# A change to a kernel

A Trainium2 kernel in raw Bass. Each change is traced through the code before it is run; then its result is given, and at the end why.

## The inputs

From the reference program:

~~~python
kernel_name = 'mk_gnn_preln_d2_gnn_r64_c79a39'
~~~

The reference program's inputs, by name, type and shape:

~~~text
x: float32 [100000, 128]
src: int32 [25000]
dst: int32 [25000]
edge_attr_128: float32 [25000, 128]
edge_attr_32: float32 [25000, 32]
edge_weight: float32 [25000]
L0_gnn_Wk: float32 [128, 128]
L0_gnn_Wq: float32 [128, 128]
L0_gnn_Wv: float32 [128, 128]
L0_gnn_W_dis: float32 [1, 8]
L0_gnn_W_beta: float32 [384, 1]
L0_gnn_ln1_g: float32 [128]
L0_gnn_ln1_b: float32 [128]
L0_gnn_W_ff1: float32 [128, 256]
L0_gnn_W_ff2: float32 [256, 128]
L1_gnn_w_in: float32 [128, 64]
L1_gnn_b_in: float32 [64]
L1_gnn_w_f1: float32 [32, 64]
L1_gnn_b_f1: float32 [64]
L1_gnn_w_f2: float32 [64, 64]
L1_gnn_b_f2: float32 [64]
L1_gnn_w_o1: float32 [64, 128]
L1_gnn_b_o1: float32 [128]
L1_gnn_w_o2: float32 [128, 128]
L1_gnn_b_o2: float32 [128]
~~~

## The kernel

This version passes the check below. Parts that the changes do not touch are left out, as marked.

~~~python
import concourse.bass as bass
from concourse import mybir
from contextlib import ExitStack
F32 = mybir.dt.float32
I32 = mybir.dt.int32
ALU = mybir.AluOpType
ACT = mybir.ActivationFunctionType
P = 128
T = 4
R = P * T
U = 4
EPS = 1e-5
# ... lines 13 to 16 left out
class At:
# ... lines 18 to 20 left out
    def slot(self, n, back=0):
        return (self.m - back) % n
    def done(self, back=0):
        return self.ones(self.m - back + 1)
    def landed(self, back=0, parts=1):
        return self.sixteens((self.m - back) // self.slots + 1, parts)
    def count(self, per, j, back=0):
        return self.rounds * (self.per_round * per) + ((self.m - back) * per + j)
    def row(self, eng, per):
        if isinstance(self.rounds, int):
            return self.m * per
        return eng.snap(self.rounds * (self.per_round * per) + self.m * per)
    def row_back(self, eng, groups, per):
        if isinstance(self.rounds, int):
            return (groups - 1 - self.m) * per
        return eng.snap((groups - 1 - self.m) * per - self.rounds * (self.per_round * per))
def walk(eng, ticks, pieces, parts=(1,), a_round=U, depth=5):
    last = max(lag for _, lag, _ in pieces)
# ... lines 39 to 51 left out
    with eng.Fori(first, rounds) as q:
        counts = {}
        for kind in dict.fromkeys(kind for kind, _, _ in pieces):
# ... lines 55 to 57 left out
            ones = {c: eng.snap(q * per + c) for c in range(low, per + 2)}
            sixteens = {(c, n): eng.snap(q * (16 * n * turns) + 16 * n * c)
# ... lines 60 to 69 left out
EACH = Groups(1, U)
SPARSE = Groups(4, 2)
ROUND = 8
def after(eng, sem, value):
    if not isinstance(value, int) or value > 0:
        eng.wait_ge(sem, value)
def held(eng, passed, sem, value):
    if not isinstance(value, int):
        eng.wait_ge(sem, value)
        eng.sem_inc(passed, 1)
    elif value > 0:
        eng.wait_ge(sem, value)
def build(nc, x, attrT, fT, w_col, w_row, src_col, dst_col, next_col, src_row, dst_row,
          Wk, Wq, Wv, W_dis, W_beta, ln1_g, ln1_b, W_ff1, W_ff2,
          w_in, b_in, w_f1, b_f1, w_f2, b_f2, w_o1, b_o1, w_o2, b_o2, out):
    N, D = x.shape
    HEADS = W_dis.shape[1]
    F = W_ff1.shape[1]
    H2 = F // P
# ... lines 89 to 91 left out
    assert GROUPS == SPARSE.every * EG
# ... lines 93 to 100 left out
    with ctx:
        def sb(name, shape, dt=F32):
            return ctx.enter_context(nc.sbuf_tensor(name, shape, dt))
# ... lines 104 to 107 left out
        def sems(*names):
            return [sem(n) for n in names]
        bank = ctx.enter_context(nc.psum_tensor("bank", [P, 8, R], F32))
        class Stats:
            def __init__(self, name, n, sb):
                self.n = n
                self.bn = sb(name + "_bn", [P, 2, n, 6])
                self.dif = sb(name + "_dif", [P, 2, n])
                self.spread = sb(name + "_spread", [P, 2, n])
                self.sq = sb(name + "_sq", [P, 2, n])
                self.mean = sb(name + "_mean", [P, 2, n])
# ... lines 119 to 141 stand in the diff
                   .then_inc(self.roots, 1)
# ... lines 143 to 160 stand in the diff
        z_bias = sb("z_bias", [P, H2])
        eps_col = sb("eps_col", [P, 1])
        half_col = sb("half_col", [P, 1])
        tiny_col = sb("tiny_col", [HEADS, 1])
        wb_x = sb("wb_x", [P, D])
        wb_d = sb("wb_d", [P, D])
# ... lines 167 to 189 left out
        consts_loaded, made, sp_passed, pool_passed, pe_passed, made_too, c_dve, c_act, c_pe, zeroed, agg_zero = sems(
            "consts_loaded", "made", "sp_passed", "pool_passed", "pe_passed", "made_too", "c_dve", "c_act", "c_pe", "zeroed", "agg_zero")
# ... lines 192 to 206 left out
        def named(prefix, words):
            return sems(*(f"{prefix}_{w}" for w in words.split()))
# ... lines 209 to 211 left out
        def fsb(name, shape, dt=F32):
            sizes = dict(zip("abc", shape[1:]))
            width = 1
            for n in sizes.values():
                width *= n
            part = room[0:shape[0], taken[0]:taken[0] + width]
            taken[0] += width
            assert taken[0] <= ROOM, name
            part = part if dt == F32 else part.bitcast(dt)
            names = " ".join(sizes)
            return part.rearrange(f"p ({names}) -> p {names}", **sizes) if len(sizes) > 1 else part
# ... lines 223 to 246 left out
        f_st = Stats("f_st", 2 * T, fsb)
        f_loaded, f_got, f_xd_out, f_q_out = (ring(n, 2) for n in ("f_loaded", "f_got", "f_xd_out", "f_q_out"))
        (f_xn_done, f_tr_done, f_h_done, f_kqv_done, f_kv_done, f_flags_done, f_prod_done, f_l_done, f_pen_done,
         f_carry_done, f_max_done, f_was_done, f_args_done, f_exps_done, f_den_done, f_lden_done, f_rden_done,
         f_rlast_done, f_spread_done, f_ev_done, f_sum_done, f_q_done) = named("f", (
             "xn_done tr_done h_done kqv_done kv_done flags_done prod_done l_done pen_done carry_done max_done was_done "
             "args_done exps_done den_done lden_done rden_done rlast_done spread_done ev_done sum_done q_done"))
        TR_S = K_ = A_ = 4
        TR_D = Q_ = E_ = 5
        V_ = R_ = 6
# ... lines 257 to 263 stand in the diff
        d_rz = fsb("d_rz", [P, H2, R])
# ... lines 265 to 279 stand in the diff
                eng.wait_ge(landed, 16 * parts * ((count - 1 - k) // len(ring) + 1))
        def nxt(eng, sem, a, groups):
            if isinstance(a.rounds, int) and a.m == groups - 1:
                eng.wait_ge(sem, a.done())
            else:
                eng.wait_ge(sem, a.done(-1))
        def first_of(a):
            return isinstance(a.rounds, int) and a.m == 0
        def nodes_stored(eng):
            all_of(eng, f_q_out, EG)
            all_of(eng, f_xd_out, EG)
            all_of(eng, d_stored, GROUPS)
        def edges_over(eng):
            for done in (b_totc_done, b_out_done, b_idx_done):
                eng.wait_ge(done, EG)
        def node_rows(dram, at):
            at = min(at, N - R) if isinstance(at, int) else at
            return dram[bass.ds(at, R), :].rearrange("(p j) d -> p j d", j=T)
        def spill(dram, at):
            return dram[bass.ds(at, P), :].rearrange("p (j d) -> p j d", j=T)
        def col_of(dram, at):
            return dram[bass.ds(at, P), :]
        def tiles(b):
            return bank[:, b].rearrange("p (j d) -> p j d", j=T)
# ... lines 304 to 309 left out
        c_b = c_row[:].rearrange("p (a d) -> p a d", a=1).to_broadcast([P, T, D])
        with nc.Block() as block:
            @block.sync
            def _(sp):
                for dst, src in LOADS:
                    sp.dma_start(dst, src).then_inc(consts_loaded, 16)
# ... lines 316 to 322 left out
                def f_load(a):
                    k = a.slot(2)
                    at_p, at_r = a.row(sp, P), a.row(sp, R)
                    held(sp, sp_passed, f_l_done, a.done(2))
# ... lines 327 to 331 left out
                def f_spill_rows(a):
                    at_p = a.row(sp, P)
                    held(sp, sp_passed, f_got[a.slot(2)], a.landed(0, 2 * T))
                    sp.dma_start(spill(xd_dram, at_p), f_x[:, a.slot(2), T:]).then_inc(f_xd_out[a.slot(2)], 16)
                def f_spill_q(a):
                    at_r = a.row(sp, R)
                    held(sp, sp_passed, f_q_done, a.done())
                    sp.dma_start(q_dram[:, bass.ds(at_r, R)], f_q[:, a.slot(2)]).then_inc(f_q_out[a.slot(2)], 16)
                def d_load(a):
                    k, at = a.slot(U), a.row(sp, R)
                    held(sp, sp_passed, d_u_done, a.done(U))
                    held(sp, sp_passed, d_xc_done, a.done(U))
                    sp.dma_start(d_x[:, k], node_rows(x, at)).then_inc(d_loaded[k], 16)
                def d_store(a):
                    k, at = a.slot(U), a.row(sp, R)
# ... lines 347 to 360 stand in the diff
                pool.iota(trash_i[:], pattern=[[P, T]], base=TRASH, channel_multiplier=1).then_inc(made, 1)
                pool.wait_ge(zeroed, 1)
                pool.affine_select(out=ident[:], in_=ident[:], compare_op=ALU.not_equal, fill=1.0, base=0,
                                   pattern=[[-1, P]], channel_multiplier=1).then_inc(made, 1)
                pool.affine_select(out=upper[:], in_=upper[:], compare_op=ALU.is_gt, fill=0.0, base=0,
# ... lines 366 to 378 left out
                def f_gathers(tiles_of_rows):
                    def step(a):
                        k = a.slot(2)
                        if tiles_of_rows[0] == 0:
                            held(pool, pool_passed, f_loaded[k], a.landed(0, 5))
                            held(pool, pool_passed, f_xn_done, a.done(2))
                            held(pool, pool_passed, f_xd_out[k], a.landed(2))
                        for i in tiles_of_rows:
                            gather(pool, f_x[:, k, i], x, f_idx[:, k, i // T, i % T:i % T + 1], N - 1, f_got[k])
                    return step
                def d_base(a):
# ... lines 390 to 403 stand in the diff
                dve.memset(tiny_col[:], 1e-16)
                dve.memset(ones_col[:], 1.0)
                dve.memset(half_col[:], 0.5).then_inc(c_dve, 1)
                dve.wait_ge(consts_loaded, ALL_LOADED)
                dve.tensor_scalar(w1_g[:], w1_raw[:], g_col[:, 0:1], None, ALU.mult)
                dve.tensor_tensor(wb_he_col[:], wb_he[:, 0:1], wb_he[:, 1:2], ALU.add)
                dve.tensor_tensor(wb_row[:], wb_x[:], wb_d[:], ALU.subtract).then_inc(c_dve, 1)
                dve.wait_ge(c_act, 3)
                dve.scalar_tensor_tensor(ssp_b[:], b_o1_col[:], 0.0, ssp_ln[:], ALU.max, ALU.add).then_inc(c_dve, 1)
                dve.wait_ge(c_dve, 3)
# ... lines 414 to 419 stand in the diff
                    f_st.on_vector(dve, a, f_x[:, a.slot(2)])
                def f_normed(a):
                    s = a.slot(2)
                    f_st.wait_rstd(dve, a)
                    after(dve, f_tr_done, a.done(1))
                    for j in range(2 * T):
                        last = dve.tensor_scalar(f_xn[:, j], f_x[:, s, j], f_st.mean[:, s, j:j + 1],
                                                 f_st.rstd[:, s, j:j + 1], ALU.subtract, ALU.mult)
                    last.then_inc(f_xn_done, 1)
                def f_flags(a):
                    s = k = a.slot(2)
                    dve.wait_ge(f_loaded[k], a.landed(0, 5))
# ... lines 432 to 441 left out
                    dve.tensor_scalar(f_pen[:], f_same[:], 1.0, FAR, ALU.subtract, ALU.mult).then_inc(f_pen_done, 1)
                def f_products(a):
                    dve.wait_ge(f_kv_done, a.done())
                    after(dve, f_l_done, a.done(1))
                    dve.tensor_tensor(f_prod[:], f_kT[:], bank[:, Q_], ALU.mult).then_inc(f_prod_done, 1)
                def f_maxima(a):
# ... lines 448 to 451 left out
                    dve.tensor_tensor_scan(f_max[:, s, 1:R + 1], f_pen[:], bank[0:HEADS, L_], f_max[:, s, 0:1], ALU.add,
                                           ALU.max).then_inc(f_max_done, 1)
                    dve.tensor_tensor(f_was[:, 0:1], f_max[:, s, 0:1], f_pen[:, 0:1], ALU.add)
                    dve.wait_ge(f_max_done, a.done())
                    dve.tensor_tensor(f_was[:, 1:R], f_max[:, s, 1:R], f_pen[:, 1:R], ALU.add).then_inc(f_was_done, 1)
                    after(dve, f_exps_done, a.done(1))
                    dve.tensor_tensor(f_arg[:, 1], bank[0:HEADS, L_], f_max[:, s, 1:R + 1], ALU.subtract)
                    dve.wait_ge(f_was_done, a.done())
                    dve.tensor_tensor(f_arg[:, 0], f_was[:], f_max[:, s, 1:R + 1], ALU.subtract).then_inc(f_args_done, 1)
                def f_denominators(a):
                    s = a.slot(2)
                    dve.wait_ge(f_exps_done, a.done())
                    dve.tensor_tensor_scan(f_den[:, s], f_ae[:, 0], f_ae[:, 1], 0.0 if first_of(a) else f_den[:, 1 - s, R - 1:R],
                                           ALU.mult, ALU.add).then_inc(f_den_done, 1)
                def f_divisors(a):
                    dve.wait_ge(f_rden_done, a.done())
                    after(dve, f_spread_done, a.done(1))
                    dve.tensor_tensor(f_rlast[:], f_rden[:], f_last[:], ALU.mult).then_inc(f_rlast_done, 1)
                def f_sums(a):
# ... lines 471 to 473 left out
                    dve.tensor_tensor(f_ev[:], f_vT[:, s], bank[:, E_], ALU.mult).then_inc(f_ev_done, 1)
                    dve.wait_ge(f_ev_done, a.done())
                    after(dve, f_q_done, a.done(2))
                    dve.tensor_tensor_scan(f_sum[:, s], bank[:, A_], f_ev[:], 0.0 if first_of(a) else f_sum[:, 1 - s, R - 1:R],
                                           ALU.mult, ALU.add).then_inc(f_sum_done, 1)
                    dve.wait_ge(f_sum_done, a.done())
                    after(dve, f_q_out[s], a.landed(2))
                    dve.tensor_tensor(f_q[:, s], f_sum[:, s], bank[:, R_], ALU.mult).then_inc(f_q_done, 1)
                def d_stats(a):
                    dve.wait_ge(d_loaded[a.slot(U)], a.landed())
                    d_xst.on_vector(dve, a, d_x[:, a.slot(U)])
                def d_centred(a):
                    s, k = a.slot(2), a.slot(U)
                    d_xst.wait_mean(dve, a)
                    after(dve, d_y_done, a.done(U))
                    for j in range(T):
# ... lines 490 to 496 stand in the diff
                    for j in range(T):
                        last = dve.scalar_tensor_tensor(d_junk[:, j], d_u[:, k, j], 1.0, wb_row[:], ALU.mult, ALU.mult,
                                                        accum_out=d_dot[:, s, j:j + 1])
                    last.then_inc(d_dot_done, 1)
                def d_logits(a):
                    s = a.slot(2)
                    dve.wait_ge(d_dot_done, a.done())
                    d_xst.wait_rstd(dve, a)
                    dve.tensor_tensor(d_arg[:, s], d_dot[:, s], d_xst.rstd[:, s], ALU.mult).then_inc(d_arg_done, 1)
                def d_gates(a):
                    s = a.slot(2)
                    dve.wait_ge(d_ex_done, a.done())
                    dve.tensor_scalar(d_exp1[:, s], d_ex[:, s], 1.0, None, ALU.add).then_inc(d_exp1_done, 1)
                    dve.wait_ge(d_exp1_done, a.done())
                    dve.reciprocal(d_beta[:, s], d_exp1[:, s]).then_inc(d_beta_done, 1)
                    dve.wait_ge(d_beta_done, a.done())
                    dve.tensor_tensor(d_scale[:, s], d_beta[:, s], d_xst.rstd[:, s], ALU.mult).then_inc(d_scale_done, 1)
# ... lines 514 to 546 stand in the diff
                                   (SPARSE, 13, f_sums), (SPARSE, 11, f_divisors), (SPARSE, 7, f_flags), (SPARSE, 9, f_maxima),
                                   (SPARSE, 10, f_denominators)], (1, 5, 2 * T), ROUND)
            @block.scalar
            def _(act):
                act.preload_act_table_set("natural_log_exp_and_others")
                act.wait_ge(consts_loaded, ALL_LOADED)
# ... lines 553 to 555 left out
                act.activation(ssp_exp[:], ssp_abs[:], ACT.Exp, scale=-1.0).then_inc(c_act, 1)
                act.wait_ge(c_act, 2)
                act.activation(ssp_ln[:], ssp_exp[:], ACT.Ln, scale=0.5, bias=half_col[:, 0:1]).then_inc(c_act, 1)
                act.wait_ge(c_dve, 5)
                def f_roots(a):
                    f_st.wait_mean(act, a)
                    f_st.on_scalar(act, a)
# ... lines 563 to 572 left out
                def f_exps(a):
                    act.wait_ge(f_args_done, a.done())
                    after(act, f_spread_done, a.done(1))
                    act.activation(f_ae[:], f_arg[:], ACT.Exp).then_inc(f_exps_done, 1)
                def f_reciprocals(a):
                    act.wait_ge(f_den_done, a.done())
                    act.activation(f_lden[:], f_den[:, a.slot(2)], ACT.Ln, bias=tiny_col[:, 0:1]).then_inc(f_lden_done, 1)
                    act.wait_ge(f_lden_done, a.done())
                    after(act, f_rlast_done, a.done(1))
                    act.activation(f_rden[:], f_lden[:], ACT.Exp, scale=-1.0).then_inc(f_rden_done, 1)
                def d_exps(a):
                    s = a.slot(2)
                    act.wait_ge(d_arg_done, a.done())
                    act.activation(d_ex[:, s], d_arg[:, s], ACT.Exp, scale=-1.0).then_inc(d_ex_done, 1)
                def d_roots(a):
                    d_xst.wait_mean(act, a)
                    d_xst.on_scalar(act, a)
                def d_roots_of_w(a):
                    act.wait_ge(d_uvar_done, a.done())
                    d_ust.on_scalar(act, a, d_uvar)
                def d_transposed(a):
                    act.wait_ge(d_tr_done, a.done())
                    act.activation(d_unT[:], bank[:, D_TR], ACT.Copy).then_inc(d_unT_done, 1)
                def d_hidden(a):
                    act.wait_ge(d_z_done, a.done())
                    after(act, d_o_done, a.done(1))
                    for h in range(H2):
# ... lines 600 to 614 stand in the diff
                                   (EACH, 4, d_last_norm), (EACH, 1, d_transposed), (SPARSE, 6, f_relus),
                                   (SPARSE, 7, f_keys)], (1,), ROUND)
            @block.tensor
            def _(pe):
                pe.wait_ge(consts_loaded, ALL_LOADED)
                pe.wait_ge(c_dve, 4)
# ... lines 621 to 626 stand in the diff
                    pe.wait_ge(f_xn_done, a.done())
                    after(pe, f_q_done, a.done(2))
                    for e, to in enumerate((TR_S, TR_D)):
                        for j in range(T):
                            last = pe.transpose(bank[:, to, j * P:(j + 1) * P], f_xn[:, e * T + j], ident[:])
                    last.then_inc(f_tr_done, 1)
                def f_products(a):
                    k = a.slot(2)
                    pe.wait_ge(f_loaded[k], a.landed(0, 5))
# ... lines 636 to 651 left out
                def d_transposes(a):
                    s = a.slot(2)
                    pe.wait_ge(d_un_done, a.done())
                    after(pe, d_unT_done, a.done(1))
                    for j in range(T):
                        last = pe.transpose(bank[:, D_TR, j * P:(j + 1) * P], d_un[:, s, j], ident[:])
                    last.then_inc(d_tr_done, 1)
                def d_up(a):
# ... lines 660 to 666 stand in the diff
                    after(pe, d_y_done, a.done(1))
                    for j in range(T):
                        for h in range(H2):
                            last = pe.matmul(tiles(D_O)[:, j], d_rz[:, h, j * P:(j + 1) * P], w2_sb[:, h],
                                             start=(h == 0), stop=(h == H2 - 1))
                    last.then_inc(d_o_done, 1)
                walk(pe, GROUPS, [(EACH, 2, d_down), (SPARSE, 12, f_spreads), (EACH, 1, d_transposes), (SPARSE, 6, f_transposes),
                                  (EACH, 1, d_up), (SPARSE, 6, f_products), (SPARSE, 8, f_logits)], (1, 5), ROUND)
# ... lines 675 to 678 left out
        sp_passed, pool_passed, pe_passed = sems("sp_passed_too", "pool_passed_too", "pe_passed_too")
# ... lines 680 to 715 left out
        (b_dot, b_arg0, b_arg, b_ex, b_exp1, b_beta, b_nbeta, b_scale, b_nm, b_flag, b_away, b_jump) = (
            fsb("b_" + n, [P, T]) for n in "dot arg0 arg ex exp1 beta nbeta scale nm flag away jump".split())
        b_xst, b_wst, b_yst, b_zst = (Stats(n, T, fsb) for n in ("b_xst", "b_wst", "b_yst", "b_zst"))
        b_loaded, b_put, b_added, b_lead_out = ring("b_loaded"), ring("b_put"), ring("b_added"), ring("b_lead_out")
        (b_next_done, b_g_done, b_tr_done, b_u_done, b_dot_done, b_arg0_done, b_arg_done, b_ex_done, b_exp1_done,
# ... lines 721 to 724 left out
         b_jump_done, b_idx_done, b_more_done, b_out_idx_done) = named("b", (
             "next_done g_done tr_done u_done dot_done arg0_done arg_done ex_done exp1_done beta_done nbeta_done "
             "a_done w_done un_done utr_done unT_done z_done rz_done o_done y_done nm_done yn_done x1_done "
             "out_done u1_done u1tr_done u1T_done hh_done fl_done abs_done exp_done ln_done pos_done ssp_done w2_done "
# ... lines 729 to 746 left out
        (c_tr_done, c_aT_done, c_z_done, c_abs_done, c_exp_done, c_ln_done, c_pos_done, c_ssp_done, c_o_done,
         c_res_done) = named("c", "tr_done aT_done z_done abs_done exp_done ln_done pos_done ssp_done o_done res_done")
        C_TR, C_Z, C_O = 0, 1, 2
        with nc.Block() as block:
            @block.sync
            def _(sp):
                def b_load(a):
                    k = a.slot(U)
                    at_p, at_r = a.row_back(sp, EG, P), a.row_back(sp, EG, R)
                    held(sp, sp_passed, b_xij_done, a.done(U))
# ... lines 757 to 765 left out
                def b_spill_lead(a):
                    at_p = a.row_back(sp, EG, P)
                    held(sp, sp_passed, b_idx_done, a.done())
                    sp.dma_start(col_of(lead_dram, at_p), b_agg_idx[:, a.slot(U)]).then_inc(b_lead_out[a.slot(U)], 16)
                walk(sp, EG, [(EACH, 0, b_load), (EACH, 6, b_spill_lead)], (1, T))
                all_of(sp, b_lead_out, EG)
                def c1_step(a, lag):
                    k = a.slot(U)
                    at_p = a.row(sp, P)
                    if lag == 0:
                        held(sp, sp_passed, c_got[k], a.landed(U, T))
                        sp.dma_start(c_idx[:, k], col_of(src_col, at_p)).then_inc(c_ready[k], 16)
                    if lag == 3:
                        held(sp, sp_passed, c_got[k], a.landed(0, T))
                        sp.dma_start(spill(y_dram, at_p), c_y[:, k]).then_inc(c_spilled[k], 16)
                walk(sp, EG, [(EACH, 0, lambda a: c1_step(a, 0)), (EACH, 3, lambda a: c1_step(a, 3))], parts=(1, T))
                all_of(sp, c_spilled, EG)
                def c2_step(a, lag):
                    k = a.slot(U)
                    at_p = a.row(sp, P)
                    held(sp, sp_passed, c_stored[k], a.landed(U, T))
# ... lines 787 to 789 left out
                walk(sp, EG, [(EACH, 0, lambda a: c2_step(a, 0))], parts=(1, T))
                all_of(sp, c_stored, EG, T)
            @block.gpsimd
            def _(pool):
                def b_store(a):
                    k, s = a.slot(U), a.slot(2)
                    held(pool, pool_passed, b_x1_done, a.done())
                    held(pool, pool_passed, b_put[a.slot(U, 2)], a.landed(2, T))
                    pool.tensor_tensor(b_out[:, s], b_x1[:], c_b, ALU.add).then_inc(b_out_done, 1)
                    held(pool, pool_passed, b_out_done, a.done())
                    held(pool, pool_passed, b_out_idx_done, a.done())
                    for j in range(T):
                        scatter(pool, out, b_out_idx[:, k, j:j + 1], b_out[:, s, j], N - 1, b_put[k])
                def b_add(a):
                    k, s = a.slot(U), a.slot(2)
                    held(pool, pool_passed, b_idx_done, a.done())
                    held(pool, pool_passed, b_totc_done, a.done())
                    held(pool, pool_passed, b_added[a.slot(U, 1)], a.landed(1, T))
                    for j in range(T):
                        pool.indirect_dma_start(agg, bass.IndirectOffsetOnAxis(ap=b_agg_idx[:, k, j:j + 1], axis=0),
                                                b_tot[:, s, j], None, bounds_check=AGG_ROWS - 1, oob_is_err=True,
                                                compute_op=ALU.add).then_inc(b_added[k], 16)
                walk(pool, EG, [(EACH, 3, b_add), (EACH, 2, b_store)], (1, T))
                all_of(pool, b_put, EG, T)
                all_of(pool, b_added, EG, T)
                def c1_step(a, lag):
                    k = a.slot(U)
                    held(pool, pool_passed, c_ready[k], a.landed())
                    held(pool, pool_passed, c_spilled[k], a.landed(U))
                    for j in range(T):
                        gather(pool, c_y[:, k, j], out, c_idx[:, k, j:j + 1], N - 1, c_got[k])
                walk(pool, EG, [(EACH, 0, lambda a: c1_step(a, 0))])
                all_of(pool, c_got, EG, T)
                def c2_step(a, lag):
                    k = a.slot(U)
                    if lag == 0:
                        held(pool, pool_passed, c_ready2[k], a.landed(0, 3))
                        held(pool, pool_passed, c_tr_done, a.done(U))
                        for j in range(T):
                            gather(pool, c_agg[:, k, j], agg, c_idx2[:, k, j:j + 1], N - 1, c_got2[k])
                    if lag == 2:
                        held(pool, pool_passed, c_res_done, a.done())
                        held(pool, pool_passed, c_stored[a.slot(U, 1)], a.landed(1, T))
                        for j in range(T):
                            scatter(pool, out, c_lead[:, k, j:j + 1], c_res[:, a.slot(2), j], N - 1, c_stored[k])
                walk(pool, EG, [(EACH, 0, lambda a: c2_step(a, 0)), (EACH, 2, lambda a: c2_step(a, 2))], parts=(1, 3, T))
            @block.vector
            def _(dve):
                dve.memset(b_ssp[FF:FF + 1, :], 1.0)
                def b_back(a):
                    s, k = a.slot(2), a.slot(U)
                    dve.wait_ge(b_loaded[k], a.landed(0, 9))
# ... lines 842 to 845 left out
                    dve.tensor_tensor_scan(b_g[:, s, ::-1], b_next[:, ::-1], b_q[:, k, ::-1],
                                           0.0 if first_of(a) else b_g[:, 1 - s, 0:1], ALU.mult, ALU.add).then_inc(b_g_done, 1)
                def b_centred(a):
                    s, k = a.slot(2), a.slot(U)
                    xs = b_x[:, k]
                    b_xst.on_vector(dve, a, xs)
                    b_xst.wait_mean(dve, a)
                    after(dve, b_w_done, a.done(1))
                    for j in range(T):
                        last = dve.tensor_scalar(b_u[:, j], xs[:, j], b_xst.mean[:, s, j:j + 1], 0.0, ALU.subtract, ALU.max)
                    last.then_inc(b_u_done, 1)
                    dve.wait_ge(b_u_done, a.done())
                    for j in range(T):
                        last = dve.scalar_tensor_tensor(b_junk[:, j], b_u[:, j], 1.0, wb_row[:], ALU.mult, ALU.mult,
                                                        accum_out=b_dot[:, j:j + 1])
                    last.then_inc(b_dot_done, 1)
                def b_logits(a):
# ... lines 863 to 865 left out
                    dve.tensor_tensor(b_arg0[:], b_dot[:], b_xst.rstd[:, s], ALU.mult).then_inc(b_arg0_done, 1)
                    dve.wait_ge(b_arg0_done, a.done())
                    dve.wait_ge(b_tr_done, a.done())
                    dve.tensor_tensor(b_arg[:], b_arg0[:], bank[:, B_T, GATE:GATE + T], ALU.add).then_inc(b_arg_done, 1)
                def b_gates(a):
                    s = a.slot(2)
                    dve.wait_ge(b_ex_done, a.done())
                    dve.tensor_scalar(b_exp1[:], b_ex[:], 1.0, None, ALU.add).then_inc(b_exp1_done, 1)
# ... lines 874 to 876 left out
                    dve.tensor_tensor(b_scale[:], b_beta[:], b_xst.rstd[:, s], ALU.mult)
                    dve.tensor_scalar(b_nbeta[:], b_beta[:], -1.0, 1.0, ALU.mult, ALU.add).then_inc(b_nbeta_done, 1)
                    dve.wait_ge(b_nbeta_done, a.done())
                    for j in range(T):
                        last = dve.tensor_scalar(b_a[:, j], tiles(B_HE)[:, j], b_nbeta[:, j:j + 1], None, ALU.mult)
# ... lines 882 to 884 left out
                    for j in range(T):
                        last = dve.scalar_tensor_tensor(b_w[:, s, j], b_u[:, j], b_scale[:, j:j + 1], b_a[:, j],
                                                        ALU.mult, ALU.add)
                    last.then_inc(b_w_done, 1)
                    dve.wait_ge(b_w_done, a.done())
                    b_wst.on_vector(dve, a, b_w[:, s])
                def b_normed(a):
# ... lines 892 to 894 left out
                    for j in range(T):
                        last = dve.tensor_scalar(b_un[:, j], b_w[:, s, j], b_wst.mean[:, s, j:j + 1],
                                                 b_wst.rstd[:, s, j:j + 1], ALU.subtract, ALU.mult)
                    last.then_inc(b_un_done, 1)
                def b_residual(a):
# ... lines 900 to 902 left out
                    dve.tensor_tensor(b_y[:], b_w[:, s], tiles(B_O), ALU.add).then_inc(b_y_done, 1)
                    dve.wait_ge(b_y_done, a.done())
                    b_yst.on_vector(dve, a, b_y)
                def b_sources(a):
                    s, k = a.slot(2), a.slot(U)
                    dve.wait_ge(b_loaded[k], a.landed(0, 9))
# ... lines 909 to 911 left out
                    after(dve, b_put[k], a.landed(U, T))
                    dve.scalar_tensor_tensor(b_out_idx[:, k], b_more[:], float(N + 1), b_idx[:, k, 1], ALU.mult, ALU.add)\
# ... lines 914 to 920 left out
                    for j in range(T):
                        last = dve.tensor_tensor(b_tri[:, j], b_eq[:, j, j * P:(j + 1) * P], upper[:], ALU.mult)
                    last.then_inc(b_tri_done, 1)
                def b_filters(a):
                    dve.wait_ge(b_ln_done, a.done())
                    after(dve, b_w2_done, a.done(1))
                    dve.tensor_tensor(b_ssp[0:FF, :], b_pos[:], b_ln[:], ALU.add).then_inc(b_ssp_done, 1)
                def b_shift(a):
                    s = a.slot(2)
                    b_yst.wait_rstd(dve, a)
                    dve.scalar_tensor_tensor(b_nm[:], b_yst.mean[:, s], -1.0, b_yst.rstd[:, s], ALU.mult, ALU.mult)\
                       .then_inc(b_nm_done, 1)
                def b_result(a):
# ... lines 934 to 936 left out
                    dve.tensor_tensor(b_x1[:], b_yn[:], b_x[:, k], ALU.add).then_inc(b_x1_done, 1)
                    dve.wait_ge(b_x1_done, a.done())
                    b_zst.on_vector(dve, a, b_x1)
                    b_zst.wait_mean(dve, a)
                    after(dve, b_u1tr_done, a.done(1))
                    for j in range(T):
                        last = dve.tensor_scalar(b_u1[:, j], b_x1[:, j], b_zst.mean[:, s, j:j + 1], 0.0, ALU.subtract, ALU.max)
                    last.then_inc(b_u1_done, 1)
                def b_messages(a):
# ... lines 946 to 948 left out
                    for j in range(T):
                        last = dve.scalar_tensor_tensor(b_hh[:, j], bank[:, B_W, j * FF:(j + 1) * FF],
                                                        b_zst.rstd[:, s, j:j + 1], b_in_row[:], ALU.mult, ALU.add)
# ... lines 952 to 957 left out
                def b_rows(a):
# ... lines 959 to 961 left out
                    dve.tensor_tensor(b_away[:], trash[:], b_srcf[:, s], ALU.subtract).then_inc(b_away_done, 1)
                    dve.wait_ge(b_away_done, a.done())
                    dve.tensor_tensor(b_jump[:], b_flag[:], b_away[:], ALU.mult).then_inc(b_jump_done, 1)
# ... lines 965 to 967 left out
                    dve.tensor_tensor(b_agg_idx[:, k], b_srcf[:, s], b_jump[:], ALU.add).then_inc(b_idx_done, 1)
# ... lines 969 to 972 left out
                def c_step(a, lag):
# ... lines 974 to 976 left out
                    dve.scalar_tensor_tensor(c_ssp[:], c_ln[:], ssp_b[:, 0:1], c_pos[:], ALU.subtract, ALU.add).then_inc(c_ssp_done, 1)
                    dve.wait_ge(c_o_done, a.done())
                    dve.wait_ge(c_ready2[k], a.landed(0, 3))
                    after(dve, c_stored[a.slot(U, 2)], a.landed(2, T))
                    dve.tensor_tensor(c_res[:, s], c_y2[:, k], tiles(C_O), ALU.add).then_inc(c_res_done, 1)
                walk(dve, EG, [(EACH, 0, lambda a: c_step(a, 0))], parts=(1, 3, T))
            @block.scalar
            def _(act):
# ... lines 985 to 987 left out
                def b_exps(a):
                    act.wait_ge(b_arg_done, a.done())
                    act.activation(b_ex[:], b_arg[:], ACT.Exp, scale=-1.0).then_inc(b_ex_done, 1)
# ... lines 991 to 1002 left out
                def b_softplus(a):
                    act.wait_ge(b_fl_done, a.done())
                    act.activation(b_abs[:], bank[0:FF, B_F], ACT.Abs, bias=bf1_col[:, 0:1]).then_inc(b_abs_done, 1)
                    after(act, b_ssp_done, a.done(1))
                    act.activation(b_pos[:], bank[0:FF, B_F], ACT.Relu, bias=bf1_col[:, 0:1]).then_inc(b_pos_done, 1)
                    act.wait_ge(b_abs_done, a.done())
                    act.activation(b_exp[:], b_abs[:], ACT.Exp, scale=-1.0).then_inc(b_exp_done, 1)
                    act.wait_ge(b_exp_done, a.done())
                    act.activation(b_ln[:], b_exp[:], ACT.Ln, scale=0.5, bias=half_col[0:FF, 0:1]).then_inc(b_ln_done, 1)
# ... lines 1012 to 1014 left out
                def b_last_norm(a):
# ... lines 1016 to 1018 left out
                    for j in range(T):
                        last = act.activation(b_yn[:, j], b_y[:, j], ACT.Identity, bias=b_nm[:, j:j + 1],
                                              scale=b_yst.rstd[:, s, j:j + 1])
# ... lines 1022 to 1037 left out
                def c_step(a, lag):
# ... lines 1039 to 1041 left out
                    act.activation(c_abs[:], bank[:, C_Z], ACT.Abs, bias=b_o1_col[:, 0:1]).then_inc(c_abs_done, 1)
                    after(act, c_ssp_done, a.done(1))
                    act.activation(c_pos[:], bank[:, C_Z], ACT.Relu, bias=b_o1_col[:, 0:1]).then_inc(c_pos_done, 1)
                    act.wait_ge(c_abs_done, a.done())
                    act.activation(c_exp[:], c_abs[:], ACT.Exp, scale=-1.0).then_inc(c_exp_done, 1)
                    act.wait_ge(c_exp_done, a.done())
                    act.activation(c_ln[:], c_exp[:], ACT.Ln, scale=0.5, bias=half_col[:, 0:1]).then_inc(c_ln_done, 1)
                walk(act, EG, [(EACH, 0, lambda a: c_step(a, 0))])
            @block.tensor
            def _(pe):
# ... lines 1052 to 1084 left out
                def b_filters_hidden(a):
                    k = a.slot(U)
                    pe.wait_ge(b_loaded[k], a.landed(0, 9))
# ... lines 1088 to 1144 left out
def kernel(**inputs):
# ... lines 1146 to 1159 left out
    src, dst, weight = filled(given['src'], n), filled(given['dst'], n), filled(given['edge_weight'], 0)
# ... lines 1161 to 1182 left out
~~~

## The check

Each version is built for the chip and then run in the instruction-level simulator with its race detector on. The run must end, and the outputs must be finite and agree with the reference within bounds. A version can fail by a data race, a semaphore race, a deadlock, NaN or inf, wrong values, a read of memory that it has not written, or a refusal by the build. The simulator fills memory that was never written with NaN and refuses most reads of bytes that still belong to an earlier tile. The race detector takes semaphore waits and drains, with what follows from them, as order. Queue order serves between TensorE's matmuls and transposes, except in the row-tile case below; on another engine it does not order a compute instruction's write after an earlier compute instruction's read, whatever the distance. It also counts as data races, when nothing orders them, two engines on one PSUM bank and 32-partition quadrant, reads included; two matmuls from different row tiles of one tiling mode into one bank and quadrant; and two Pool instructions in which different Q7 cores both read or both write the same 16 partitions, the cores being counted from each operand's start partition. A wait on an engine's compute instruction covers its earlier compute instructions. Most reads of SBUF or PSUM bytes last written under another tensor's name are refused, padding included.

## Change 1, to the kernel above

~~~diff
--- before.py
+++ after.py
@@ -119,23 +119,40 @@
                 self.var = sb(name + "_var", [P, 2, n])
                 self.ln = sb(name + "_ln", [P, 2, n])
                 self.rstd = sb(name + "_rstd", [P, 2, n])
-                self.steps, self.roots = sems(name + "_steps", name + "_roots")
+                self.read, self.steps, self.roots = sems(name + "_read", name + "_steps", name + "_roots")
             def on_vector(self, dve, a, src):
+                self.statistics(dve, a, src)
+                self.combine(dve, a)
+            def statistics(self, dve, a, src):
                 s = a.slot(2)
                 for j in range(self.n):
                     last = dve.bn_stats(self.bn[:, s, j], src[:, j])
-                last.then_inc(self.steps, 1)
-                dve.wait_ge(self.steps, a.count(4, 1))
-                of = lambda c: self.bn[:, s, :, c]
-                dve.tensor_tensor(self.dif[:, s], of(1), of(4), ALU.subtract).then_inc(self.steps, 1)
-                dve.tensor_tensor(self.spread[:, s], of(2), of(5), ALU.add)
-                dve.wait_ge(self.steps, a.count(4, 2))
-                dve.scalar_tensor_tensor(self.mean[:, s], self.dif[:, s], -0.5, of(1), ALU.mult, ALU.add)
+                last.then_inc(self.read, 1)
+            def of(self, s, c):
+                return self.bn[:, s, :, c]
+            def combine(self, dve, a):
+                s = a.slot(2)
+                dve.wait_ge(self.read, a.done())
+                dve.tensor_tensor(self.dif[:, s], self.of(s, 1), self.of(s, 4), ALU.subtract).then_inc(self.steps, 1)
+                dve.tensor_tensor(self.spread[:, s], self.of(s, 2), self.of(s, 5), ALU.add)
+                dve.wait_ge(self.steps, a.count(3, 1))
+                dve.scalar_tensor_tensor(self.mean[:, s], self.dif[:, s], -0.5, self.of(s, 1), ALU.mult, ALU.add)
                 dve.scalar_tensor_tensor(self.sq[:, s], self.dif[:, s], 0.25, self.dif[:, s], ALU.mult, ALU.mult)\
                    .then_inc(self.steps, 1)
-                dve.wait_ge(self.steps, a.count(4, 3))
+                dve.wait_ge(self.steps, a.count(3, 2))
                 dve.scalar_tensor_tensor(self.var[:, s], self.spread[:, s], 1.0 / D, self.sq[:, s], ALU.mult, ALU.add)\
                    .then_inc(self.steps, 1)
+            def combine_on_pool(self, pool, a, passed):
+                s = a.slot(2)
+                held(pool, passed, self.read, a.done())
+                pool.tensor_tensor(self.dif[:, s], self.of(s, 1), self.of(s, 4), ALU.subtract).then_inc(self.steps, 1)
+                pool.tensor_tensor(self.spread[:, s], self.of(s, 2), self.of(s, 5), ALU.add)
+                held(pool, passed, self.steps, a.count(4, 1))
+                pool.tensor_tensor(self.sq[:, s], self.dif[:, s], self.dif[:, s], ALU.mult).then_inc(self.steps, 1)
+                held(pool, passed, self.steps, a.count(4, 2))
+                pool.tensor_scalar(self.mean[:, s], self.sq[:, s], D / 4.0, None, ALU.mult).then_inc(self.steps, 1)
+                held(pool, passed, self.steps, a.count(4, 3))
+                pool.tensor_tensor(self.var[:, s], self.mean[:, s], self.spread[:, s], ALU.add).then_inc(self.steps, 1)
             def on_scalar(self, act, a, var=None):
                 s = a.slot(2)
                 act.activation(self.ln[:, s], (self.var if var is None else var)[:, s], ACT.Ln, bias=eps_col[:, 0:1])\
@@ -143,18 +160,20 @@
                 act.wait_ge(self.roots, a.count(2, 1))
                 act.activation(self.rstd[:, s], self.ln[:, s], ACT.Exp, scale=-0.5).then_inc(self.roots, 1)
             def wait_mean(self, eng, a):
-                eng.wait_ge(self.steps, a.count(4, 4))
+                eng.wait_ge(self.steps, a.count(3, 3))
             def wait_rstd(self, eng, a):
                 eng.wait_ge(self.roots, a.count(2, 2))
         ident = sb("ident", [P, P])
         upper = sb("upper", [P, P])
         ones_col = sb("ones_col", [P, 1])
+        mean_of = sb("mean_of", [P, P])
         head_of = sb("head_of", [P, HEADS])
         head_to = sb("head_to", [HEADS, P])
         trash = sb("trash", [P, T])
         trash_i = sb("trash_i", [P, T], I32)
         w1_raw = sb("w1_raw", [P, F])
         w1_g = sb("w1_g", [P, F])
+        w1_c = sb("w1_c", [P, F])
         w2_sb = sb("w2_sb", [P, H2, D])
         g_col = sb("g_col", [P, 1])
         b_col = sb("b_col", [P, 1])
@@ -257,7 +276,7 @@
         L_ = 7
         d_x = fsb("d_x", [P, U, T, D])
         d_xc = fsb("d_xc", [P, U, T, D])
-        d_out = fsb("d_out", [P, 2, T, D])
+        d_out = fsb("d_out", [P, U, T, D])
         d_u = fsb("d_u", [P, U, T, D])
         d_un = fsb("d_un", [P, 2, T, D])
         d_unT = fsb("d_unT", [P, R])
@@ -265,15 +284,16 @@
         d_y = fsb("d_y", [P, 2, T, D])
         d_yn = fsb("d_yn", [P, 2, T, D])
         d_junk = fsb("d_junk", [P, T, D])
-        (d_dot, d_arg, d_ex, d_exp1, d_beta, d_scale, d_scale2, d_uvar, d_t, d_nm) = (
-            fsb("d_" + n, [P, 2, T]) for n in "dot arg ex exp1 beta scale scale2 uvar t nm".split())
-        d_xst, d_ust, d_yst = Stats("d_xst", T, fsb), Stats("d_ust", T, fsb), Stats("d_yst", T, fsb)
+        (d_dot, d_arg, d_ex, d_exp1, d_beta, d_scale, d_scale2, d_uvar, d_t, d_ysum, d_ymean, d_ysq, d_yln, d_yrstd, d_nm) = (
+            fsb("d_" + n, [P, 2, T]) for n in "dot arg ex exp1 beta scale scale2 uvar t ysum ymean ysq yln yrstd nm".split())
+        d_squares = fsb("d_squares", [P, T, D])
+        d_xst, d_ust = Stats("d_xst", T, fsb), Stats("d_ust", T, fsb)
         d_loaded, d_stored = ring("d_loaded"), ring("d_stored")
         (d_u_done, d_dot_done, d_arg_done, d_ex_done, d_exp1_done, d_beta_done, d_scale_done, d_scale2_done, d_uvar_done,
          d_t_done, d_un_done, d_tr_done, d_unT_done, d_z_done, d_rz_done, d_o_done, d_y_done, d_nm_done, d_yn_done,
-         d_xc_done, d_out_done) = named("d", (
+         d_xc_done, d_out_done, d_ymean_done, d_squares_done, d_yroots) = named("d", (
              "u_done dot_done arg_done ex_done exp1_done beta_done scale_done scale2_done uvar_done t_done un_done "
-             "tr_done unT_done z_done rz_done o_done y_done nm_done yn_done xc_done out_done"))
+             "tr_done unT_done z_done rz_done o_done y_done nm_done yn_done xc_done out_done ymean_done squares_done yroots"))
         D_TR, D_Z, D_O = 0, 1, 3
         def all_of(eng, ring, count, parts=1):
             for k, landed in enumerate(ring):
@@ -347,14 +367,15 @@
                     held(sp, sp_passed, d_out_done, a.done())
                     if isinstance(at, int) and at > N - R:
                         held(sp, sp_passed, d_stored[a.slot(U, 1)], a.landed(1))
-                    sp.dma_start(node_rows(out, at), d_out[:, a.slot(2)]).then_inc(d_stored[k], 16)
+                    sp.dma_start(node_rows(out, at), d_out[:, k]).then_inc(d_stored[k], 16)
                 walk(sp, GROUPS, [(SPARSE, 3, f_load), (EACH, 0, d_load), (SPARSE, 9, f_spill_rows), (SPARSE, 18, f_spill_q),
-                                  (EACH, 9, d_store)], (1, 2 * T), ROUND)
+                                  (EACH, 8, d_store)], (1, 2 * T), ROUND)
                 nodes_stored(sp)
             @block.gpsimd
             def _(pool):
                 pool.memset(ident[:], 0.0)
                 pool.memset(upper[:], 1.0)
+                pool.memset(mean_of[:], 1.0 / D)
                 pool.memset(head_of[:], float(D // HEADS) ** -0.5)
                 pool.memset(head_to[:], 1.0)
                 pool.memset(zeros[:], 0.0).then_inc(zeroed, 1)
@@ -390,14 +411,23 @@
                     held(pool, pool_passed, d_out_done, a.done(U))
                     held(pool, pool_passed, d_loaded[a.slot(U)], a.landed())
                     pool.tensor_tensor(d_xc[:, a.slot(U)], d_x[:, a.slot(U)], c_b, ALU.add).then_inc(d_xc_done, 1)
+                def d_moments(a):
+                    d_ust.combine_on_pool(pool, a, pool_passed)
+                def d_normed(a):
+                    s = a.slot(2)
+                    held(pool, pool_passed, d_t_done, a.done())
+                    held(pool, pool_passed, d_tr_done, a.done(2))
+                    t = d_t[:, s].rearrange("p (j a) -> p j a", a=1).to_broadcast([P, T, D])
+                    pool.tensor_tensor(d_un[:, s], d_u[:, a.slot(U)], t, ALU.mult).then_inc(d_un_done, 1)
                 def d_result(a):
                     held(pool, pool_passed, d_yn_done, a.done())
                     held(pool, pool_passed, d_xc_done, a.done())
-                    held(pool, pool_passed, d_stored[a.slot(U, 2)], a.landed(2))
-                    pool.tensor_tensor(d_out[:, a.slot(2)], d_yn[:, a.slot(2)], d_xc[:, a.slot(U)], ALU.add)\
+                    held(pool, pool_passed, d_stored[a.slot(U)], a.landed(U))
+                    pool.tensor_tensor(d_out[:, a.slot(U)], d_yn[:, a.slot(2)], d_xc[:, a.slot(U)], ALU.add)\
                         .then_inc(d_out_done, 1)
                 walk(pool, GROUPS, [(EACH, 4, d_result), (SPARSE, 1, f_gathers((0, 1, 2))), (SPARSE, 2, f_gathers((3, 4, 5))),
-                                    (SPARSE, 3, f_gathers((6, 7))), (EACH, 0, d_base)], (1, 5), ROUND)
+                                    (SPARSE, 3, f_gathers((6, 7))), (EACH, 0, d_base), (EACH, 1, d_normed), (EACH, 0, d_moments)],
+                     (1, 5), ROUND)
             @block.vector
             def _(dve):
                 dve.memset(eps_col[:], EPS)
@@ -414,6 +444,7 @@
                 dve.tensor_copy(ssp_rep[:], ssp_b[:, 0:1].to_broadcast([P, P])).then_inc(c_dve, 1)
                 dve.wait_ge(c_pe, 1)
                 dve.tensor_copy(z_bias[:], bank[:, 0, 0:H2])
+                dve.tensor_tensor(w1_c[:], w1_g[:], bank[:, 2, 0:F], ALU.subtract)
                 dve.tensor_tensor(c_row[:], bank[:, 1, 0:D], b_o2_row[:], ALU.add).then_inc(c_dve, 1)
                 def f_stats(a):
                     dve.wait_ge(f_got[a.slot(2)], a.landed(0, 2 * T))
@@ -490,7 +521,8 @@
                         last = dve.tensor_scalar(d_u[:, k, j], d_x[:, k, j], d_xst.mean[:, s, j:j + 1], 0.0, ALU.subtract, ALU.max)
                     last.then_inc(d_u_done, 1)
                     dve.wait_ge(d_u_done, a.done())
-                    d_ust.on_vector(dve, a, d_u[:, k])
+                    after(dve, d_uvar_done, a.done(2))
+                    d_ust.statistics(dve, a, d_u[:, k])
                 def d_dots(a):
                     s, k = a.slot(2), a.slot(U)
                     dve.wait_ge(d_u_done, a.done())
@@ -514,33 +546,28 @@
                     dve.wait_ge(d_scale_done, a.done())
                     dve.tensor_tensor(d_scale2[:, s], d_scale[:, s], d_scale[:, s], ALU.mult).then_inc(d_scale2_done, 1)
                     dve.wait_ge(d_scale2_done, a.done())
-                    d_ust.wait_mean(dve, a)
-                    dve.tensor_tensor(d_uvar[:, s], d_scale2[:, s], d_ust.var[:, s], ALU.mult).then_inc(d_uvar_done, 1)
+                    dve.wait_ge(d_ust.steps, a.count(4, 4))
+                    dve.scalar_tensor_tensor(d_uvar[:, s], d_scale2[:, s], 1.0 / D, d_ust.var[:, s], ALU.mult, ALU.mult)\
+                       .then_inc(d_uvar_done, 1)
                 def d_normed(a):
-                    s, k = a.slot(2), a.slot(U)
+                    s = a.slot(2)
                     d_ust.wait_rstd(dve, a)
+                    after(dve, d_un_done, a.done(2))
                     dve.tensor_tensor(d_t[:, s], d_scale[:, s], d_ust.rstd[:, s], ALU.mult).then_inc(d_t_done, 1)
-                    dve.wait_ge(d_t_done, a.done())
-                    after(dve, d_tr_done, a.done(2))
-                    for j in range(T):
-                        last = dve.tensor_scalar(d_un[:, s, j], d_u[:, k, j], d_ust.mean[:, s, j:j + 1], d_t[:, s, j:j + 1],
-                                                 ALU.subtract, ALU.mult)
-                    last.then_inc(d_un_done, 1)
                 def d_residual(a):
                     s, k = a.slot(2), a.slot(U)
                     dve.wait_ge(d_o_done, a.done())
                     after(dve, d_yn_done, a.done(2))
                     for j in range(T):
                         last = dve.scalar_tensor_tensor(d_y[:, s, j], d_u[:, k, j], d_scale[:, s, j:j + 1],
-                                                        tiles(D_O)[:, j], ALU.mult, ALU.add)
+                                                        tiles(D_O)[:, j], ALU.mult, ALU.add, accum_out=d_ysum[:, s, j:j + 1])
                     last.then_inc(d_y_done, 1)
                     dve.wait_ge(d_y_done, a.done())
-                    d_yst.on_vector(dve, a, d_y[:, s])
+                    dve.tensor_scalar(d_ymean[:, s], d_ysum[:, s], -1.0 / D, None, ALU.mult).then_inc(d_ymean_done, 1)
                 def d_shift(a):
                     s = a.slot(2)
-                    d_yst.wait_rstd(dve, a)
-                    dve.scalar_tensor_tensor(d_nm[:, s], d_yst.mean[:, s], -1.0, d_yst.rstd[:, s], ALU.mult, ALU.mult)\
-                       .then_inc(d_nm_done, 1)
+                    dve.wait_ge(d_yroots, a.count(2, 2))
+                    dve.tensor_tensor(d_nm[:, s], d_ymean[:, s], d_yrstd[:, s], ALU.mult).then_inc(d_nm_done, 1)
                 walk(dve, GROUPS, [(EACH, 4, d_shift), (EACH, 1, d_logits), (EACH, 3, d_residual),
                                    (SPARSE, 8, f_products), (EACH, 0, d_stats), (EACH, 1, d_gates), (SPARSE, 6, f_normed),
                                    (EACH, 0, d_centred), (EACH, 1, d_normed), (EACH, 0, d_dots), (SPARSE, 4, f_stats),
@@ -600,15 +627,24 @@
                         last = act.activation(d_rz[:, h], bank[:, D_Z + h], ACT.Relu, bias=z_bias[:, h:h + 1])
                     last.then_inc(d_rz_done, 1)
                 def d_roots_of_y(a):
-                    d_yst.wait_mean(act, a)
-                    d_yst.on_scalar(act, a)
+                    s = a.slot(2)
+                    act.wait_ge(d_ymean_done, a.done())
+                    after(act, d_squares_done, a.done(1))
+                    for j in range(T):
+                        last = act.activation(d_squares[:, j], d_y[:, s, j], ACT.Square, bias=d_ymean[:, s, j:j + 1],
+                                              accum_out=d_ysq[:, s, j:j + 1])
+                    last.then_inc(d_squares_done, 1)
+                    act.wait_ge(d_squares_done, a.done())
+                    act.activation(d_yln[:, s], d_ysq[:, s], ACT.Ln, scale=1.0 / D, bias=eps_col[:, 0:1]).then_inc(d_yroots, 1)
+                    act.wait_ge(d_yroots, a.count(2, 1))
+                    act.activation(d_yrstd[:, s], d_yln[:, s], ACT.Exp, scale=-0.5).then_inc(d_yroots, 1)
                 def d_last_norm(a):
                     s = a.slot(2)
                     act.wait_ge(d_nm_done, a.done())
                     after(act, d_out_done, a.done(2))
                     for j in range(T):
                         last = act.activation(d_yn[:, s, j], d_y[:, s, j], ACT.Identity, bias=d_nm[:, s, j:j + 1],
-                                              scale=d_yst.rstd[:, s, j:j + 1])
+                                              scale=d_yrstd[:, s, j:j + 1])
                     last.then_inc(d_yn_done, 1)
                 walk(act, GROUPS, [(EACH, 1, d_exps), (EACH, 2, d_hidden), (SPARSE, 5, f_roots), (SPARSE, 10, f_exps), (SPARSE, 11, f_reciprocals),
                                    (EACH, 3, d_roots_of_y), (EACH, 0, d_roots), (EACH, 1, d_roots_of_w),
@@ -621,6 +657,7 @@
                 pe.wait_ge(made_too, 1)
                 for h in range(H2):
                     pe.matmul(bank[:, 0, h:h + 1], w1_raw[:, h * P:(h + 1) * P], b_col[:], start=True, stop=True)
+                pe.matmul(bank[:, 2, 0:F], mean_of[:], w1_g[:], start=True, stop=True)
                 pe.matmul(bank[:, 1, 0:D], ssp_rep[:], w_o2_sb[:], start=True, stop=True).then_inc(c_pe, 1)
                 pe.wait_ge(c_dve, 5)
                 def f_transposes(a):
@@ -660,7 +697,7 @@
                     pe.wait_ge(d_unT_done, a.done())
                     after(pe, d_rz_done, a.done(1))
                     for h in range(H2):
-                        last = pe.matmul(bank[:, D_Z + h], w1_g[:, h * P:(h + 1) * P], d_unT[:], start=True, stop=True)
+                        last = pe.matmul(bank[:, D_Z + h], w1_c[:, h * P:(h + 1) * P], d_unT[:], start=True, stop=True)
                     last.then_inc(d_z_done, 1)
                 def d_down(a):
                     pe.wait_ge(d_rz_done, a.done())
~~~

### Trace

1. Hunks in order.
 - Stats: new semaphore `read`; `on_vector` becomes `statistics` plus `combine` (3 `steps` per group); new `combine_on_pool` (4 `steps`); `wait_mean` moves to `count(3, 3)`.
 - New SBUF tensors `mean_of` and `w1_c`; `d_out` goes from 2 to U=4 slots; `d_yst` is replaced by `d_ysum`, `d_ymean`, `d_ysq`, `d_yln`, `d_yrstd`, `d_squares`; three new `d_` semaphores.
 - SP: the store reads `d_out[:, k]`, lag 9 to 8.
 - Pool: memset of `mean_of`; `d_moments` (lag 0) and `d_normed` (lag 1); `d_result` waits four groups back.
 - DVE: `w1_c` from bank 2; `d_centred` only takes statistics; `d_uvar` carries 1/D; `d_normed` makes only `d_t`; residual accumulates `d_ysum`; `d_shift` uses `d_yroots`.
 - ACT: Square with accumulation, Ln, Exp. PE: a matmul into bank 2; `d_up` uses `w1_c`.

2. Is the algebra kept? With D=128, a row gives two halves of 64. Total M2 = M2a + M2b + dif²·D/4. Pool makes `sq`=dif², `mean`=sq·32, `var`=mean+spread, which is D times the variance. `d_uvar` multiplies by `1.0 / D`. The name `mean` holds scratch, but no printed line reads `d_ust.mean` any more. The mean subtraction moves to `w1_c` = w1_g minus its column mean; sum over k of (u−ū)t·w equals sum of u·t·(w−w̄). `mean_of` is symmetric, so the transposed stationary operand does no harm. The y path: `d_ymean` = −sum/D, Square(y−mean), Ln(ysq/D+eps), Exp(−0.5·), shift = (−mean)·rstd. Signs agree.

3. Constants. Who writes `mean_of` before PE reads it? Pool's memset precedes the `zeros` memset that increments `zeroed`; Pool waits `zeroed` before its later work, and PE waits `made_too`, a signal whose increment is in lines left out. `ident` and the other constants came earlier by that road. `w1_g` is covered by `c_dve` 4. Bank 2 takes F columns; F=H2·128, and `D_Z + h` below `D_O`=3 gives H2=2, so 256 fp32, one bank. `c_pe` sits on the later bank 1 matmul and covers bank 2. `w1_c` is written before the `c_row` instruction that raises `c_dve` to 5, for which PE waits. Bank 2 is not reused by `d_up` before that.

4. Stats counts. Group 0 of `on_vector`: read=1, steps 1, 2, 3, with waits 1, 1, 2 and `wait_mean` 3. Group 1: read 2, waits 4, 5, final 6. Pool: dif→1, sq→2, mean→3, var→4; group 1 waits 5, 6, 7 and DVE waits 8. `spread` has no increment, but the wait for step 3 covers it before `var`. Is rewriting `bn` in slot s ordered after its reads two groups back on DVE? The wait on `read` of the group between covers all earlier DVE instructions.

5. WAR on `d_ust`. Group 2 writes `bn` slot 0; Pool read it in group 0. `after(dve, d_uvar_done, a.done(2))` waits for 1, and that instruction followed `steps`≥4, thus all Pool reads. Pool's group-2 dif, sq, mean and var follow `read`≥3, which sits behind the same wait, so its own slots and DVE's read of `var` are ordered.

6. `d_t` and `d_un`. Pool reads `d_t[:, s]`; DVE rewrites it after `d_un_done`≥m−1. `d_un` slot m−2 is read by PE; Pool holds on `d_tr_done` done(2). Pool newly reads `d_u[k]`; DVE rewrites k four groups later after `d_y_done` of group m, and that follows `d_o_done`, rz, z, unT, tr and `d_un_done` of m. The removed DVE wait on `d_t_done` ordered later rewriting of `d_scale`; `d_gates` of m+2 comes after the residual's wait on `d_y_done`, which covers it. The view `p (j a) -> p j a` with a=1 broadcasts [P,T] to [P,T,D]; all operands are SBUF, legal for Pool, starting at partition 0.

7. The y chain, group m at tick m+3. Residual(m) waits `d_yn_done` for m−2; that ACT instruction followed `d_nm_done`, which followed the old `d_ymean` read of `d_ysum`. So `d_y`, `d_ysum`, `d_ymean` and `d_nm` are free. ACT rewrites `d_ysq`, `d_yln`, `d_yrstd` after `d_ymean_done`(m): DVE had by then passed `d_yroots` of m−1 in `d_shift` and `d_yn_done` of m−2. ACT's own reads are therefore covered by a wait. `d_squares` has its own wait. `accum_out` on DVE already exists in `d_dots` with mult/mult, giving a sum, so the reduction does not follow the second op. One tensor input is PSUM, which is legal. ScalarE's accumulator output sums along the free dimension, as the Trainium skill's page on activation tables states. Whether Square is in the preloaded set is not settled there, though cheap functions are called filler; the LUT page puts square among the 1-ULP functions.

8. Stores. Result(4) waits for store(0) on ring 0 at 16; results 0..3 give landed(U)=0 and skip. Result(8) waits 32. The expression (m−4)//4+1 is never below 0, as the older (m−2)//4+1. The reader of a `d_out` slot is finished before its rewrite. The overlapping last store still waits for the previous one. No two stores share a ring semaphore in flight.

9. Deadlock? Pool tick m: result(m−4) needs ACT tick m up to `d_last_norm`, which needs DVE stats(m) and gates(m−1); gates needs moments(m−1), Pool tick m−1. Hidden(m−2) needs up(m−2), from `d_un`(m−2), Pool tick m−1. Then Pool normed(m−1) needs `d_t`(m−1), DVE tick m after `d_centred`(m), which needs `d_loaded`(m) and uvar(m−2). Moments(m) needs `read`(m), same DVE tick, already before `d_t`. SP: result(m−4) needs store(m−8), SP tick m; load(m) before it needs xc(m−4) and u(m−4), older. Gathers at 4g+1 need SP `f_load` at 4g+3, behind store(4g−6), Pool tick 4g−2. No cycle appears. First trip: Pool ticks 0 and 1 run base and moments with no result, so DVE gates(0) finds steps at 4.

10. Space and semaphores. Room growth is 1024+512+40−104 floats, about 5.8 KiB; `w1_c` and `mean_of` add 1.5 KiB. ROOM and the total are in lines left out. Semaphores grow by 8 (7·3−8·2+3); the printed names come to about 200, though some lists are cut.

11. The forecast is a pass. The riskiest new access is Pool's reuse of `d_ust` statistics against DVE, closed by `after(dve, d_uvar_done, a.done(2))`; next is ACT's rewrite of `d_yrstd`, closed through residual's wait on `d_yn_done`. The remaining doubt is the unformed space or semaphore total.

Verdict before the run: it passes the check (chance of passing: 80 in 100).

### Result

The version passed the check.

## Why change 1 passed

A near version deadlocked:

~~~text
DeadlockException: Deadlock detected!
simulate(): machine quiescent with 12 timeline(s) still parked — deadlock:
  Core 0: SP waits for PE, PE waits for PL, PL waits for SP.
  The program has branches, so an instruction said to be still to come may never run.
  Core 0: SP is stuck at I-143 (DMACopy, kernel.py:347): f_l_done (Sem129) is 0 and must be >= 1. PE I-7663 (Matmult, kernel.py:682) would add 1, but comes 9 instructions after I-7652, where PE is stuck; 10 more instructions would add to it.
[cut]
~~~

From that version to this one:

~~~diff
--- before.py
+++ after.py
@@ -277,5 +277,5 @@
         d_x = fsb("d_x", [P, U, T, D])
         d_xc = fsb("d_xc", [P, U, T, D])
-        d_out = fsb("d_out", [P, 2, T, D])
+        d_out = fsb("d_out", [P, U, T, D])
         d_u = fsb("d_u", [P, U, T, D])
         d_un = fsb("d_un", [P, 2, T, D])
@@ -368,7 +368,7 @@
                     if isinstance(at, int) and at > N - R:
                         held(sp, sp_passed, d_stored[a.slot(U, 1)], a.landed(1))
-                    sp.dma_start(node_rows(out, at), d_out[:, a.slot(2)]).then_inc(d_stored[k], 16)
+                    sp.dma_start(node_rows(out, at), d_out[:, k]).then_inc(d_stored[k], 16)
                 walk(sp, GROUPS, [(SPARSE, 3, f_load), (EACH, 0, d_load), (SPARSE, 9, f_spill_rows), (SPARSE, 18, f_spill_q),
-                                  (EACH, 9, d_store)], (1, 2 * T), ROUND)
+                                  (EACH, 8, d_store)], (1, 2 * T), ROUND)
                 nodes_stored(sp)
             @block.gpsimd
@@ -423,6 +423,6 @@
                     held(pool, pool_passed, d_yn_done, a.done())
                     held(pool, pool_passed, d_xc_done, a.done())
-                    held(pool, pool_passed, d_stored[a.slot(U, 2)], a.landed(2))
-                    pool.tensor_tensor(d_out[:, a.slot(2)], d_yn[:, a.slot(2)], d_xc[:, a.slot(U)], ALU.add)\
+                    held(pool, pool_passed, d_stored[a.slot(U)], a.landed(U))
+                    pool.tensor_tensor(d_out[:, a.slot(U)], d_yn[:, a.slot(2)], d_xc[:, a.slot(U)], ALU.add)\
                         .then_inc(d_out_done, 1)
                 walk(pool, GROUPS, [(EACH, 4, d_result), (SPARSE, 1, f_gathers((0, 1, 2))), (SPARSE, 2, f_gathers((3, 4, 5))),
~~~

The easiest place to break was a ring of waits that the change opens by moving `d_normed` to Pool: PE's transposes now need Pool, and Pool's queue first runs `d_result`, which waits for a store.

The near version's message gives the ring. SP stands at `f_l_done` >= 1 with value 0, so at `f_load` of sparse group 2, tick 11. The add comes from `f_logits` of group 0, PE tick 8. Earlier in that tick, likely, PE waits in `d_transposes` for `d_un` of group 7. Pool makes it in tick 8 after `d_result` of group 4, which there needed the store of group 2. With store lag 9 that store also falls in SP tick 11, behind the blocked `f_load`.

Here `held(pool, pool_passed, d_stored[a.slot(U)], a.landed(U))`, made legal by four `d_out` slots, asks only for the store of group 0, SP tick 8. In general `f_load` of g sits at tick 4g+3, and the Pool tick 4g that it depends on needs only SP tick 4g. Four slots with lag 9 would need SP tick 9, also before 11 (not run).

The kernel before the change had two slots and lag 9, but its `d_un` came from DVE, so PE tick 8 did not wait behind `d_result` of group 4. The rule, in-order queues with blocking waits, comes from code and message.

On a chip. No chip run of this version is shown, and a pass in the simulator leaves that open.

The trace in hindsight. The forecast was right. Step 9 decided it: "result(m−4) needs store(m−8), SP tick m" is the edge that breaks the ring. Its search was incomplete: for `f_load` it followed only the preceding stores and left out `f_l_done`, the edge in the message. That wait leads to PE tick 4g, Pool tick 4g and SP tick 4g, so it closes. Step 11 ranked the `d_ust` reuse as riskiest and did not name the store ring.

The recounts agree: 1472 floats of room growth, 8 more semaphores, waits 16 and 32.

Steps 3 and 10 rested on left-out lines, and step 7 left Square's table set open. The pass settles the space and semaphore totals for the build, and the values of Square and the accumulated sum in the simulator only.

To carry over. When work moves to a queue that also waits for stores, follow the storing queue's other waits tick by tick back to that work, including waits for a slower sparse stage. Check that the store asked for is issued before the first wait that depends on the moved work.
